# A change to a kernel

A Trainium2 kernel in raw Bass. Each change is traced through the code before it is run; then its result is given, and at the end why.

## The inputs

From the reference program:

~~~python
kernel_name = 'mk_perceiver_d1_seqx_r2_9a9650'
~~~

The reference program's inputs, by name, type and shape:

~~~text
x: float32 [16, 64, 512]
ctx_768: float32 [16, 1601, 384]
L0_xattn_ln1_g: float32 [512]
L0_xattn_ln1_b: float32 [512]
L0_xattn_ln2_g: float32 [384]
L0_xattn_ln2_b: float32 [384]
L0_xattn_Wq: float32 [512, 512]
L0_xattn_bq: float32 [512]
L0_xattn_Wk: float32 [384, 512]
L0_xattn_bk: float32 [512]
L0_xattn_Wv: float32 [384, 512]
L0_xattn_bv: float32 [512]
L0_xattn_Wo: float32 [512, 512]
L0_xattn_bo: float32 [512]
L0_attn_Wq: float32 [512, 512]
L0_attn_bq: float32 [512]
L0_attn_Wk: float32 [512, 512]
L0_attn_bk: float32 [512]
L0_attn_Wv: float32 [512, 512]
L0_attn_bv: float32 [512]
L0_attn_Wo: float32 [512, 512]
L0_attn_bo: float32 [512]
L0_attn_rel_emb: float32 [1023, 32]
L0_ffn_W1: float32 [2048, 512]
L0_ffn_b1: float32 [2048]
L0_ffn_W2: float32 [512, 2048]
L0_ffn_b2: float32 [512]
~~~

## The kernel

This version passes the check below. Parts that the changes do not touch are left out, as marked.

~~~python
from contextlib import ExitStack
import concourse.bass as bass
from concourse import mybir
F32 = mybir.dt.float32
F16 = mybir.dt.float16
BF16 = mybir.dt.bfloat16
ALU = mybir.AluOpType
ACT = mybir.ActivationFunctionType
AX = mybir.AxisListType
P = 128
def build_program(nc, A, out):
    B, L, D = A["x"].shape
    _, S, DC = A["ctx_768"].shape
    E = A["L0_xattn_Wq"].shape[1]
    ROWS = B * L
    NT = ROWS // P
    KD, KC, KE = D // P, DC // P, E // P
    FT = S // P
    TAIL = S - FT * P
    NJ = FT + 1
    NP = B // 2
    CH = 4
    NCH = (NJ + CH - 1) // CH
    NL = (NJ + 1) // 2
# ... lines 25 to 30 stand in the diff
    with ctx:
        def sb(name, shape, dt=F32):
            return ctx.enter_context(nc.sbuf_tensor(name, shape, dt))
        def sem(name):
            return ctx.enter_context(nc.semaphore(name))
        bank = [ctx.enter_context(nc.psum_tensor(f"bank{i}", [P, 512], F32)) for i in range(2)]
        s_ps = ctx.enter_context(nc.psum_tensor("s_ps", [P, 2048], F32))
        scores_ps = [s_ps[:, 0:1024], s_ps[:, 1024:2048]]
        u_ps = ctx.enter_context(nc.psum_tensor("u_ps", [P, 512], F32))
        max_ps = ctx.enter_context(nc.psum_tensor("max_ps", [P, 512], F32))
        ones_f = sb("ones_f", [P, P])
        ident_f = sb("ident_f", [P, P])
# ... lines 43 to 45 left out
        VEC = {}
# ... lines 47 to 52 left out
        NVEC = rows
# ... lines 54 to 61 left out
        t_vec = sb("t_vec", [P, KE])
        u_const = sb("u_const", [P, KC])
        c_const = sb("c_const", [P, 1])
# ... lines 65 to 68 left out
        def carve(at, shape, dt=F32):
            size = 1
            for n in shape[1:]:
                size *= n
            size *= mybir.dt.size(dt)
            assert at % 4 == 0 and at + size <= AREA, (at, size)
            v = area[0:shape[0], at // 4:(at + size + 3) // 4]
            v = v if dt == F32 else v.bitcast(dt)
            if len(shape) > 2:
                letters = "abcde"[:len(shape) - 1]
                v = v.rearrange(f"p ({' '.join(letters)}) -> p {' '.join(letters)}", **{l: n for l, n in zip(letters[1:], shape[2:])})
            return v, at + (size + 3) // 4 * 4
        at = 0
        wq, at = carve(at, [P, KD, E])
        wk, at = carve(at, [P, KC, E])
        wqT, at = carve(at, [P, KE, D])
        wkT, at = carve(at, [P, KE, DC + 1])
        wqk, at = carve(at, [P, KD, DC + 1])
# ... lines 87 to 90 left out
        vec_rows, _ = carve(at, [NVEC, P])
        xwvo, at = carve(at, [P, KC, D])
# ... lines 93 to 96 left out
        abv, _ = carve(at, [P, D])
        xvo_bias, at = carve(at, [P, D])
        F = A["L0_ffn_b1"].shape[0]
        KF = F // P
        H = D // A["L0_attn_rel_emb"].shape[1]
        DH = D // H
        HC = P // DH
        HP = H // 2
        REL = 2 * L
        MAXP = (A["L0_attn_rel_emb"].shape[0] + 1) // 2
# ... lines 107 to 112 stand in the diff
        small, at = carve(at, [P, 80])
        DENSE_BIG = at
# ... lines 115 to 121 left out
        a_sb, at = carve(at, [P, KC, ROWS])
# ... lines 123 to 126 left out
        pb, at = carve(at, [P, NK])
# ... lines 128 to 133 left out
        mx, at = carve(at, [P, NCH])
        mone, at = carve(at, [P, 1])
        mq, at = carve(at, [P, 1])
        ebias, at = carve(at, [P, 1])
        zs, at = carve(at, [P, 3])
        zt, at = carve(at, [P, 1])
        rz, at = carve(at, [P, 2])
        pT = yT_all[:, KC, :].rearrange("p (s k) -> p s k", k=P)
        NSLOT = ROWS // P
        at = 0
        awq, at = carve(at, [P, KD, D])
        awk, at = carve(at, [P, KD, D])
        awv, at = carve(at, [P, KD, D])
        awo, at = carve(at, [P, KD, D])
        cnat, at = carve(at, [P, DC])
        assert at <= DENSE_KEPT
        at = DENSE_BIG
        w1T, at = carve(at, [P, KD, F], F16)
        w2T, at = carve(at, [P, KF, D], F16)
        c2T, at = carve(at, [P, KC, P])
# ... lines 154 to 161 stand in the diff
        early_wraw = [carve(at + i * WPIECE * 4, [P, WPIECE])[0] for i in range(2)]
        ssb, at = carve(at, [P, H, L])
        psb, at = carve(at, [P, H, L])
        ptT, at = carve(at, [P, HP, P])
        ctxT, at = carve(at, [P, KD, P])
        zn, at = carve(at, [P, D])
        zh, at = carve(at, [P, KD, P], F16)
        zl, at = carve(at, [P, KD, P], F16)
        wneg, _ = carve(at, [P, WPIECE], F16)
        wter = [carve(at + (i + 1) * WPIECE * 2, [P, WPIECE], F16)[0] for i in range(3)]
        gf, at = carve(at, [P, KF, P])
        gh, at = carve(at, [P, KF, P], F16)
        gl, at = carve(at, [P, KF, P], F16)
        xb2, at = carve(at, [P, D])
        ot, at = carve(at, [P, D])
        xc, at = carve(at, [P, D])
        zc, at = carve(at, [P, D])
# ... lines 179 to 184 left out
        STAT1, MV1, VE1, RS1, STAT2, MV2, VE2, RS2 = 0, 6, 8, 9, 10, 16, 18, 19
        WSUM, WSCALE, WTHR, WNTHR, BMAX, FS, FINV, BEXP = 56, 28, 30, 32, 39, 40, 41, 42
# ... lines 187 to 192 stand in the diff
                    "wk_loaded xvo_loaded").split()
        names += ("ln_stat ln_aggr ln_var ln_rstd ln_done xT_ready yT_out").split()
        names += ("query_weights_ps query_weights_out crow_ps cq_products cq_sums cq_ready folded_ps a_ready xvo_ps "
# ... lines 196 to 200 left out
        names += ("dense_loaded rows_loaded abv_loaded zeros_done anti_ready small_ps b1_step b1_max_step "
                    "small_step small_done wsum_done wthr_ready neg_done ternary_done turned_w_ps turned_w_taken "
# ... lines 203 to 217 left out
        tb = [s_ps[:, 512 * i:512 * (i + 1)] for i in range(4)]
        xb3 = [bank[0], bank[1], max_ps]
        OUT_S = 3 * KE
        OUT_T = OUT_S + KE
# ... lines 222 to 240 left out
        def at_least(eng, semaphore, value):
            if not (isinstance(value, int) and value <= 0):
                eng.wait_ge(semaphore, value)
# ... lines 244 to 250 left out
        tbank = [bank[0], bank[1], s_ps[:, 1536:2048]]
        def wait_alone(eng, semaphore, value):
            eng.wait_ge(s["ident_ready"], 1)
            eng.wait_ge(semaphore, value)
        out_rows = out.rearrange("b l d -> (b l) d")
        def rows(t):
            return slice(t * P, (t + 1) * P) if isinstance(t, int) else bass.ds(t * P, P)
        def tile(t):
            return x_sb[:, t, :] if isinstance(t, int) else x_sb[:, bass.ds(t, 1), :].squeeze(1)
        def run_dense(eng, step):
# ... lines 261 to 267 stand in the diff
            step(NT + 1, False, False, True)
        block = ctx.enter_context(nc.Block())
        @block.sync
        def _(sp):
            sp.dma_start(wk[:, :, :], A["L0_xattn_Wk"].rearrange("(c p) e -> p c e", p=P)).then_inc(s["wk_loaded"], 16)
            sp.dma_start(wq[:, :, :], A["L0_xattn_Wq"].rearrange("(c p) e -> p c e", p=P)).then_inc(s["wq_loaded"], 16)
            for key, (r, n) in VEC.items():
                sp.dma_start(vec_rows[r:r + n, :], A["L0_" + key].rearrange("(c p) -> c p", p=P)).then_inc(s["vec_loaded"], 16)
            for t in range(NT):
                sp.dma_start(x_sb[:, t, :], A["x"].rearrange("b l d -> (b l) d")[t * P:(t + 1) * P, :]).then_inc(x_loaded[t // (NT // 2)], 16)
            def load_pair(p, k):
                b = p % 2
                for u in range(2):
                    if 2 * k < FT:
                        full = ctx_in[2 * p + u, 0:FT * P, :].rearrange("(p j) d -> p j d", j=FT)
                        sp.dma_start(raw[b][:, u, 2 * k:2 * k + 2, :], full[:, 2 * k:2 * k + 2, :]).then_inc(raw_loaded[b][k], 16)
                    else:
                        sp.dma_start(raw[b][0:TAIL, u, FT, :], ctx_in[2 * p + u, FT * P:S, :]).then_inc(raw_loaded[b][k], 16)
            def load_next(p, k):
                sp.wait_ge(s["tile_weighted"], NJ * (p - 2) + min(2 * k + 2, NJ))
# ... lines 288 to 290 left out
            sp.wait_ge(s["query_weights_ps"], 2 * KE + KD + 4)
            sp.dma_start(xwv, A["L0_xattn_Wv"].rearrange("(c p) e -> p c e", p=P)).then_inc(s["xvo_loaded"], 16)
            sp.dma_start(xwo, A["L0_xattn_Wo"].rearrange("(c p) e -> p c e", p=P)).then_inc(s["xvo_loaded"], 16)
            sp.wait_ge(s["xT_ready"], NT)
            sp.wait_ge(s["cq_sums"], NT)
            for k in range(NL):
                load_pair(1, k)
            def load_for_sum(i):
                if i >= 4:
                    sp.wait_ge(s["wsum_done"], 2 * (i - 3))
                src = w_piece(i)
                sp.dma_start(wsum_raw[:, i % 4, :].rearrange("p (c e) -> p c e", c=src.shape[1]), src).then_inc(wsum_loaded[i % 4], 16)
            sp.wait_ge(s["a_ready"], 2 * KC)
            sp.wait_ge(s["xvo_ps"], XVO_ROW + 1)
# ... lines 305 to 307 left out
            for h in range(HC):
                sp.dma_start(rel_rows[:, h, :], A["L0_attn_rel_emb"][first_rel:first_rel + REL, :]).then_inc(s["rows_loaded"], 16)
            for dst, key in ((xbo, "xattn_bo"), (abo, "attn_bo"), (fb2, "ffn_b2")):
                sp.dma_start(dst, A["L0_" + key].partition_broadcast(P)).then_inc(s["rows_loaded"], 16)
# ... lines 312 to 316 left out
            sp.wait_ge(s["wsum_done"], 2 * NW)
            for dst, key in ((awq, "attn_Wq"), (awk, "attn_Wk"), (awv, "attn_Wv"), (awo, "attn_Wo")):
                sp.dma_start(dst, A["L0_" + key].rearrange("(c p) e -> p c e", p=P)).then_inc(s["dense_loaded"], 16)
            sp.wait_ge(s["pt_taken"], len(PT_USES))
            def load_w(i):
                if i in W_BEFORE:
                    sp.wait_ge(s["ternary_done"], W_BEFORE[i] + 1)
                src = w_piece(i)
                sp.dma_start(wraw[W_BUF[i]].rearrange("p (c e) -> p c e", c=src.shape[1]), src).then_inc(wraw_loaded[W_BUF[i]], 16)
# ... lines 326 to 337 stand in the diff
                for v in range(2):
                    src = bass.AP(tensor=skew.tensor, offset=v * L * H * REL + L - 1, ap=[[H * REL - 1, L], [REL, H], [1, L]])
                    sp.dma_start(rsk[v * L:(v + 1) * L, :, :], src).then_inc(s["skew_loaded"], 16)
            def store(t):
                wait_alone(sp, s["out_ready"], t + 1)
                sp.dma_start(out_rows[rows(t), :], ot).then_inc(s["stored"], 16)
# ... lines 344 to 353 left out
            sp.wait_ge(s["stored"], 16 * NT)
        @block.gpsimd
        def _(pool):
# ... lines 357 to 361 left out
            for i in range(4):
                sl = slice(NT // 2 * (i % 2), NT // 2 * (i % 2 + 1))
                pool.wait_ge(s["ln_var"], i + 1)
                pool.tensor_tensor(ln_r[:, sl], ln_ve[:, sl], minus_half[:, 0:NT // 2], ALU.pow).then_inc(s["ln_rstd"], 1)
# ... lines 366 to 372 left out
            def norm(p, j, u):
                b, i, m = p % 2, stat_at(u, j), P if j < FT else TAIL
                pool.tensor_scalar(raw[b][0:m, u, j, :], raw[b][0:m, u, j, :], negmu[b][0:m, i:i + 1], rs[b][0:m, i:i + 1],
                                   ALU.add, ALU.mult).then_inc(s["key_normed"], 1)
# ... lines 377 to 390 left out
            pool.wait_ge(s["rows_loaded"], 16 * (HC + 3))
            pool.tensor_tensor(xbo, xbo, xvo_bias, ALU.add).then_inc(s["x_biased"], 1)
            pool.wait_ge(s["x_biased"], 1)
            def with_bias(ts):
# ... lines 395 to 402 stand in the diff
                if isinstance(t, int) and t == 0:
                    with_bias(range(1, NT))
                if att:
                    pw(VE2, RS2, t - 1, "ln2_var", "ln2_rstd")
                    pool.wait_ge(s["att_out_taken"], t)
                    at_least(pool, s["out_ready"], t - 1)
                    pool.tensor_tensor(xb2, zc, fb2, ALU.add).then_inc(s["residual2_ready"], 1)
            run_dense(pool, dense)
        @block.scalar
# ... lines 412 to 424 stand in the diff
            act.wait_ge(s["query_weights_ps"], 2 * KE + 2)
            for e in range(KE):
                act.activation(t_vec[:, e:e + 1], u_ps[:, KE + e:KE + e + 1], ACT.Identity, bias=col("xattn_bq", e), scale=1.0).then_inc(s["query_weights_out"], 1)
# ... lines 428 to 436 stand in the diff
                    act.copy(yT_all[:, :, t * P:(t + 1) * P], xb3[t % 3][:, :].rearrange("p (c r) -> p c r", c=KD)).then_inc(s["yT_out"], 1)
            def xvo_out(i, src):
                act.wait_ge(s["xvo_ps"], i + 1)
                if i == 0:
                    for e in range(KE):
                        act.activation(sv_vec[:, e:e + 1], src[:, e:e + 1], ACT.Identity, bias=col("xattn_bv", e), scale=1.0).then_inc(s["xvo_taken"], 1)
                elif i <= XVO_TURNED:
                    act.copy(wvT[:, i - 1, :], src[:, 0:DC]).then_inc(s["xvo_taken"], 1)
                elif i < XVO_ROW:
                    m = i - XVO_TURNED - 1
                    act.activation(xwvo[:, m, :], src[:, :], ACT.Identity, bias=0.0, scale=col("xattn_ln2_g", m)).then_inc(s["xvo_taken"], 1)
# ... lines 448 to 453 stand in the diff
                    act.wait_ge(wsum_loaded[i % 4], 16 * (i // 4 + 1))
                part = wsum_raw[:, i % 4, half * WPIECE // 2:(half + 1) * WPIECE // 2]
                act.activation(part, part, ACT.Abs, bias=0.0, scale=1.0, accum_out=sm(WSUM + 2 * i + half)).then_inc(s["wsum_done"], 1)
            def evacuate(p, j):
                c, m = NCH * p + j // CH, P if j < FT else TAIL
                if c == 1:
                    act.wait_ge(s["cq_sums"], NT)
                at_least(act, s["chunk_scored"], c - 1)
                for u in range(2):
                    i = 2 * (NJ * p + j) + u
                    act.wait_ge(s["key_turned"], i + 1)
                    act.copy(xT[c % 2][:, u, :, (j % CH) * P:(j % CH) * P + m],
                             tbank[i % 3][:, 0:KC * P].rearrange("p (c k) -> p c k", c=KC)[:, :, 0:m]).then_inc(s["turned_copied"], 1)
            def exps(q, part):
                act.wait_ge(s["exp_bias_ready"], q + 1)
                src, sl = ((s_ps[:, 0:CH * P], slice(0, CH * P)), (max_ps[:, 0:TAIL], slice(FT * P, NK)),
# ... lines 470 to 472 left out
            def pt_out(q, g):
# ... lines 474 to 479 left out
                act.copy(pT[0:m, o:o + n, :], max_ps[0:m, 0:n * P].rearrange("p (s k) -> p s k", k=P)).then_inc(s["pt_taken"], 1)
            def context_out(r):
                act.wait_ge(s["pt_turned"], PT_COUNT[r, NCH] + 1)
                act.copy(cT[:, :, r * P:(r + 1) * P], max_ps[:, 0:KC * P].rearrange("p (c q) -> p c q", c=KC)).then_inc(s["pt_taken"], 1)
# ... lines 484 to 503 left out
            def gelus(t, f4s):
                for f4 in f4s:
                    act.wait_ge(s["hidden_ps"], 4 * t + f4 + 1)
                    if f4 % 2 == 0:
                        at_least(act, s["gelu_low_ready%d" % (f4 // 2)], t)
                    for f in range(4):
                        act.activation(gf[:, 4 * f4 + f, :], FBANK[f4][:, f * P:(f + 1) * P], ACT.Gelu, bias=col("ffn_b1", 4 * f4 + f),
                                       scale=1.0).then_inc(s["gelu_done"], 1)
            def row_exp(t):
                act.wait_ge(s["rowsub_done"], t + 1)
                act.activation(psb, ssb, ACT.Exp, bias=0.0, scale=1.0).then_inc(s["rowexp_done"], 1)
# ... lines 515 to 521 stand in the diff
                at_least(act, s["v_ps"], t)
                act.copy(yT.rearrange("p a b -> p (a b)"), ws[:, :]).then_inc(s["yT_taken"], 1)
            def q_out(t):
                act.wait_ge(s["q_ps"], t + 1)
                for m in range(KD):
# ... lines 527 to 546 stand in the diff
                act.copy(zh.rearrange("p a b -> p (a b)"), ww[:, :]).then_inc(s["z_high_ready"], 1)
            def turned_out(t, place):
                if not isinstance(t, int) or t > 1:
                    return
                for g in TURN_AT[t].get(place, []):
                    act.wait_ge(s["turned_w_ps"], g + 1)
                    i, half = g // 2, g % 2
                    src = u_ps[:, :].bitcast(F16)
                    if i < NW // 2:
                        act.copy(w1T[:, 2 * half:2 * half + 2, 4 * i * P:4 * (i + 1) * P], src.rearrange("p (o f) -> p o f", o=2)).then_inc(s["turned_w_taken"], 1)
                    else:
                        act.copy(w2T[:, 8 * half:8 * half + 8, (i - 4) * P:(i - 3) * P], src.rearrange("p (f o) -> p f o", f=8)).then_inc(s["turned_w_taken"], 1)
            def dense(t, proj, att, ffn):
# ... lines 560 to 570 left out
                    row_exp(t - 1)
                if proj:
                    q_out(t)
# ... lines 574 to 580 stand in the diff
                for place in ("att_turn", "values", "att_values", "att_o"):
                    turned_out(t, place)
            run_dense(act, dense)
# ... lines 584 to 591 stand in the diff
                    ins = pe.transpose(tb[e][:, c * P:(c + 1) * P], wk[:, c, e * P:(e + 1) * P], ident_f[:, :])
                ins.then_inc(s["query_weights_ps"], 1)
            pe.wait_ge(s["wq_loaded"], 16)
            for e in range(KE):
                pe.wait_ge(s["query_weights_out"], e + 1)
# ... lines 597 to 602 stand in the diff
                    for c in range(kk):
                        ins = pe.matmul(u_ps[:, KE * n + e:KE * n + e + 1], w[:, c, e * P:(e + 1) * P], col(vec_key, c),
                                        start=(c == 0), stop=(c == kk - 1))
                ins.then_inc(s["query_weights_ps"], 1)
            pe.wait_ge(s["query_weights_out"], OUT_S)
            for c in range(KD):
# ... lines 609 to 622 stand in the diff
                    at_least(pe, s["yT_out"], t - 2)
# ... lines 624 to 629 stand in the diff
                    ins = pe.matmul(tb[3][:, c * P:(c + 1) * P], wqk[:, c, DC:DC + 1].to_broadcast([P, P]), ident_f[:, :], start=True, stop=True)
                ins.then_inc(s["crow_ps"], 1)
            def fold(h, m, dst):
                if m == 0:
                    pe.wait_ge(s["yT_out"], NT // 2 * (h + 1))
                    pe.wait_ge(s["query_weights_out"], OUT_C)
                for c in range(KD):
                    ins = pe.matmul(dst[:, :], wqk[:, c, m * P:(m + 1) * P], yT_all[:, c, h * 512:(h + 1) * 512], start=(c == 0), stop=(c == KD - 1))
                ins.then_inc(s["folded_ps"], 1)
# ... lines 639 to 656 left out
            def extra(j):
                kind, i = EXTRA[j]
                dst = (u_ps, max_ps)[j % 2]
                if kind == "fold":
                    if i >= 2:
                        pe.wait_ge(s["a_ready"], KC + i - 1)
                    fold(1, i, dst)
                else:
                    if i < 2:
                        pe.wait_ge(s["a_ready"], KC + i + 2)
# ... lines 667 to 677 stand in the diff
                    pe.wait_ge(s["yT_out"], NT)
                for u in range(2):
                    i = 2 * (NJ * p + j) + u
                    if i == 2:
                        pe.wait_ge(s["cq_sums"], NT)
# ... lines 683 to 686 left out
                    at_least(pe, s["turned_copied"], i - 2)
# ... lines 688 to 690 left out
            def scores(p, ch):
                x = xT[(NCH * p + ch) % 2]
                n = CH * P if ch < NCH - 1 else TAIL
                if ch == 0 and p in (0, NP // 2):
                    pe.wait_ge(s["a_ready"], KC * (1 + p // (NP // 2)))
# ... lines 696 to 759 left out
            def small_sums():
                pe.wait_ge(s["anti_ready"], 1)
                pe.wait_ge(s["rows_loaded"], 16 * (HC + 3))
                pe.matmul(wr[:, 0:REL], rel_rows.rearrange("r h d -> r (h d)"), anti_f[:, :], start=True, stop=True).then_inc(s["small_ps"], 1)
                pe.wait_ge(s["wsum_done"], 2 * NW)
                pe.matmul(ww[:, 0:2 * NW], ones_f[:, :], sm(WSUM, 2 * NW), start=True, stop=True).then_inc(s["small_ps"], 1)
                pe.wait_ge(s["b1_step"], 1)
                pe.transpose(gbank[0][0:1, 0:P], sm(BMAX), ident_f[:, :]).then_inc(s["small_ps"], 1)
                pe.wait_ge(s["b1_step"], 2)
                pe.matmul(gbank[1][:, 0:2], ones_f[0:1, :], small[0:1, 44:46], start=True, stop=True).then_inc(s["small_ps"], 1)
            def turn_w(t, place):
                if not isinstance(t, int) or t > 1:
                    return
                for g in TURN_AT[t].get(place, []):
                    i, half = g // 2, g % 2
                    pe.wait_ge(s["ternary_done"], i + 1)
                    at_least(pe, s["turned_w_taken"], g)
                    for b in range(8):
                        at = (b % 4) * D + (2 * half + b // 4) * P if i < NW // 2 else (8 * half + b) * P
                        ins = pe.transpose(u_ps[:, b * P // 2:(b + 1) * P // 2].bitcast(F16), wter[i % 3][:, at:at + P], ident_h[:, :])
                    ins.then_inc(s["turned_w_ps"], 1)
            def xattn_o(t):
                pe.wait_ge(s["context_tile_ready"], t + 1)
                at_least(pe, s["att_out_taken"], t - 1)
                for c in range(KC):
# ... lines 785 to 797 stand in the diff
                    if f4 == 0:
                        pe.wait_ge(s["z_low_ready"], t + 1)
# ... lines 800 to 807 left out
            def att_turn(t):
                pe.wait_ge(s["probs_ready"], t + 1)
                for i in range(2):
                    for q in range(4):
                        hp = 4 * i + q
# ... lines 813 to 819 left out
            def ffn_out(t, quarters):
                half = quarters[0] // 2
                pe.wait_ge(s["gelu_low_ready%d" % half], t + 1)
                if quarters[0] == 0:
                    at_least(pe, s["out_ready"], t)
                for f in range(KF // 4 * quarters[0], KF // 4 * (quarters[-1] + 1)):
                    for g in (gh, gl):
                        ins = pe.matmul(u_ps[:, :], g[:, f, :], w2T[:, f, :], start=(f == 0 and g is gh), stop=(f == KF - 1 and g is gl))
                if quarters[-1] == 3:
# ... lines 829 to 841 stand in the diff
                    pe.wait_ge(s["gelu_done"], KF * (t - 2) + (12 if w is awq else 16))
                for m in range(KD):
                    for c in range(KD):
# ... lines 845 to 865 stand in the diff
                for c in range(KD):
                    ins = pe.transpose(ww[:, c * P:(c + 1) * P], zn[:, c * P:(c + 1) * P], ident_f[:, :])
                ins.then_inc(s["z_turned"], 1)
            def dense(t, proj, att, ffn):
# ... lines 870 to 887 left out
                if ffn:
                    ffn_in(t - 2, [3])
# ... lines 890 to 896 stand in the diff
                    turn_w(t, "k")
                if ffn:
# ... lines 899 to 901 left out
                if proj:
                    relative(t)
# ... lines 904 to 910 stand in the diff
                    values(t)
                turn_w(t, "values")
# ... lines 913 to 924 left out
        def _(dve):
            def stats(w):
# ... lines 927 to 938 left out
                if j % 2 or j == NJ - 1:
# ... lines 940 to 942 left out
                    dve.tensor_scalar(ve[b][:, sl], mv[b][:, sl, 1], EPS, None, ALU.add).then_inc(s["var_ready"], 1)
                    dve.tensor_scalar(negmu[b][:, sl], mv[b][:, sl, 0], -1.0, None, ALU.mult).then_inc(s["negmu_ready"], 1)
            dve.wait_ge(s["vec_turned"], 1)
            dve.tensor_copy(vec[:, :], max_ps[:, 0:NVEC]).then_inc(s["vec_ready"], 1)
            dve.tensor_scalar(vec_s[:, :], max_ps[:, 0:NVEC], SCALE, None, ALU.mult).then_inc(s["vec_ready"], 1)
            for u in range(2):
                dve.memset(mv[u][:, :, :], 1.0).then_inc(s["padding_set"], 1)
            def row_stats(i, h):
                src = (x_sb, y)[i]
                half = range(NT // 2 * h, NT // 2 * (h + 1))
# ... lines 953 to 963 left out
            def row_norm(i, h):
                src = (x_sb, y)[i]
# ... lines 966 to 983 left out
            def query_constants():
                dve.wait_ge(s["crow_ps"], 1)
                dve.wait_ge(s["ln_done"], 2 * NT)
                for t in range(NT):
                    at_least(dve, s["cq_sums"], t)
                    dve.tensor_tensor_reduce(yw, y[:, t, :], tb[3][:, :], 1.0, 0.0, ALU.mult, ALU.add, cq[:, t:t + 1]).then_inc(s["cq_sums"], 1)
                dve.wait_ge(s["cq_sums"], NT)
                dve.wait_ge(s["query_weights_out"], OUT_C)
                dve.tensor_scalar(cq[:, :], cq[:, :], c_const[:, :], SCALE, ALU.add, ALU.mult).then_inc(s["cq_ready"], 1)
# ... lines 993 to 1017 left out
            def context(r):
# ... lines 1019 to 1021 left out
                dve.tensor_scalar(cnat, u_ps[:, 0:DC], rz[:, r % 2:r % 2 + 1], None, ALU.mult).then_inc(s["context_scaled"], 1)
# ... lines 1023 to 1046 left out
            def link(ins):
                chain[0] += 1
                ins.then_inc(s["small_step"], 1)
                dve.wait_ge(s["small_step"], chain[0])
            def small_values():
                dve.wait_ge(s["small_ps"], 3)
                dve.tensor_reduce(small[0:1, 44:45], gbank[0][0:1, 0:P], AX.X, ALU.max).then_inc(s["b1_max_step"], 1)
                dve.tensor_reduce(small[0:1, 45:46], gbank[0][0:1, 0:P], AX.X, ALU.max).then_inc(s["b1_max_step"], 1)
                dve.wait_ge(s["b1_max_step"], 2)
                dve.tensor_scalar(ksc[:, :], vec[:, VEC["attn_bk"][0]:VEC["attn_bk"][0] + KD], DH ** -0.5, None, ALU.mult).then_inc(s["b1_step"], 1)
                for w in range(2):
                    link(dve.tensor_reduce(sm(WSCALE + w), ww[:, NW * w:NW * (w + 1)], AX.X, ALU.add))
                link(dve.tensor_scalar(sm(WTHR, 2), sm(WSCALE, 2), 1.0 / (F * D), 1e-8, ALU.mult, ALU.max))
# ... lines 1060 to 1062 left out
                dve.wait_ge(s["small_ps"], 4)
                INT = mybir.dt.int32
                link(dve.tensor_scalar(sm(BEXP), gbank[1][:, 0:1], float(D), None, ALU.add))
# ... lines 1066 to 1075 stand in the diff
                at_least(dve, s["ternary_done"], i)
                dve.tensor_scalar(wneg, wraw[W_BUF[i]], sm(WNTHR + i // 4), None, ALU.is_lt).then_inc(s["neg_done"], 1)
                dve.wait_ge(s["neg_done"], i + 1)
                at_least(dve, s["turned_w_ps"], 2 * (i - 2))
# ... lines 1080 to 1082 left out
            dve.tensor_reduce(sm(BMAX), vec[:, VEC["ffn_b1"][0]:VEC["ffn_b1"][0] + KF], AX.X, ALU.max, apply_absolute_value=True).then_inc(s["b1_step"], 1)
            def context_tile(t):
                at_least(dve, s["xattn_ps"], t)
                src = cT[:, :, t * P:(t + 1) * P] if isinstance(t, int) else cT[:, :, bass.ds(t * P, P)]
                dve.tensor_copy(c2T, src).then_inc(s["context_tile_ready"], 1)
            def layer_norm(t, src, dst, stat, mvc, vec_, rsc, names):
                a, b, c_, d_, e_ = names
                dve.bn_stats(sm(stat, 6), src).then_inc(s[a], 1)
# ... lines 1091 to 1093 left out
                dve.tensor_scalar(sm(vec_), sm(mvc + 1), EPS, None, ALU.add).then_inc(s[c_], 1)
                dve.wait_ge(s[d_], t + 1)
                dve.tensor_scalar(dst, src, sm(mvc), sm(rsc), ALU.subtract, ALU.mult).then_inc(s[e_], 1)
# ... lines 1097 to 1103 stand in the diff
                dve.wait_ge(s["radd_done"], t + 1)
                dve.tensor_reduce(rows16[:, 0, :], ssb, AX.X, ALU.max).then_inc(s["rowmax_done"], 1)
                dve.wait_ge(s["rowmax_done"], t + 1)
                dve.tensor_tensor(ssb, ssb, rows16[:, 0, :].unsqueeze(2).to_broadcast([P, H, L]), ALU.subtract).then_inc(s["rowsub_done"], 1)
            def softmax_b(t):
                dve.wait_ge(s["rowexp_done"], t + 1)
                dve.tensor_reduce(rows16[:, 1, :], psb, AX.X, ALU.add).then_inc(s["rowsum_done"], 1)
# ... lines 1111 to 1119 left out
                dve.tensor_tensor(psb, psb, rows16[:, 4, :].unsqueeze(2).to_broadcast([P, H, L]), ALU.mult).then_inc(s["probs_ready"], 1)
            def x1(t):
                dve.wait_ge(s["x_biased"], t + 2)
                dve.wait_ge(s["xattn_ps"], t + 1)
                dve.tensor_tensor(xc, tile(t), ws[:, :], ALU.add).then_inc(s["xattn_taken"], 1)
                dve.wait_ge(s["xattn_taken"], t + 1)
                dve.tensor_tensor(tile(t), xc, abo, ALU.add).then_inc(s["residual_ready"], 1)
                layer_norm(t, xc, yn, STAT1, MV1, VE1, RS1, ("ln1_stats", "ln1_moments", "ln1_var", "ln1_rstd", "y_ready"))
            def x2(t):
# ... lines 1129 to 1131 left out
                dve.tensor_tensor(zc, tile(t), ws[:, :], ALU.add).then_inc(s["att_out_taken"], 1)
                dve.wait_ge(s["att_out_taken"], t + 1)
                layer_norm(t, zc, zn, STAT2, MV2, VE2, RS2, ("ln2_stats", "ln2_moments", "ln2_var", "ln2_rstd", "z_ready"))
            def gelu_parts(t, half):
                sl = slice(KF // 2 * half, KF // 2 * (half + 1))
                dve.wait_ge(s["gelu_done"], KF * t + KF // 2 * (half + 1))
                if half == 0:
                    at_least(dve, s["ffn_out_ps"], t)
                dve.tensor_scalar(gh[:, sl, :], gf[:, sl, :], sm(FS), None, ALU.mult).then_inc(s["gelu_high_ready"], 1)
                dve.wait_ge(s["gelu_high_ready"], 2 * t + half + 1)
# ... lines 1142 to 1162 stand in the diff
            def result(t):
                dve.wait_ge(s["ffn_out_ps"], t + 1)
                dve.wait_ge(s["residual2_ready"], t + 1)
                at_least(dve, s["stored"], 16 * t)
                dve.scalar_tensor_tensor(out=ot, in0=u_ps[:, :], scalar=sm(FINV), in1=xb2, op0=ALU.mult, op1=ALU.add).then_inc(s["out_ready"], 1)
            def dense(t, proj, att, ffn):
# ... lines 1169 to 1188 left out
                if first == 1:
                    ternary(6)
# ... lines 1191 to 1198 stand in the diff
                    ternary(2)
                    ternary(3)
# ... lines 1201 to 1222 left out
~~~

## The check

Each version is built for the chip and then run in the instruction-level simulator with its race detector on. The run must end, and the outputs must be finite and agree with the reference within bounds. A version can fail by a data race, a semaphore race, a deadlock, NaN or inf, wrong values, a read of memory that it has not written, or a refusal by the build. The simulator fills memory that was never written with NaN and refuses most reads of bytes that still belong to an earlier tile.

## Change 1, to the kernel above

~~~diff
--- before.py
+++ after.py
@@ -25,6 +25,7 @@
     LEAD = 4
     NB = (NJ + 1) // 2
     NK = FT * P + TAIL
+    WARM = 20
     SCALE = float(E) ** -0.5
     EPS = 1e-5
     ctx = ExitStack()
@@ -107,6 +108,7 @@
         rows16, _ = carve(at, [P, 5, H])
         rel_rows, at = carve(at, [REL, HC, DH])
         relbd, at = carve(at, [P, HC, REL])
+        relT = relbd[:, 0, :]
         xbo, at = carve(at, [P, D])
         abo, at = carve(at, [P, D])
         fb2, at = carve(at, [P, D])
@@ -154,8 +156,8 @@
         yn, at = carve(at, [P, D])
         yT, at = carve(at, [P, KD, P])
         q2T, at = carve(at, [P, KD, P])
-        kbd, at = carve(at, [P, KD, 2, HC, L])
-        vbd, at = carve(at, [P, HP, 2, 2, DH])
+        k2T, at = carve(at, [P, KD, P])
+        v2, at = carve(at, [P, 2, D // 2])
         anti_f, _ = carve(at, [P, P])
         gs, at = carve(at, [P, H, REL])
         rsk, at = carve(at, [P, H, L])
@@ -187,6 +189,7 @@
         ksc = sm(48, KD)
         skew = nc.dram_tensor("skew", (P, H * REL), F32, kind="Internal").ap()
         ws, wr, ww = bank[0], bank[1], max_ps
+        hbank = [s_ps[:, 512 * i:512 * (i + 1)] for i in range(HC)]
         gbank = [scores_ps[1][:, 0:512], scores_ps[1][:, 512:1024]]
         names = []
         names += ("consts_ready ident_ready padding_set vec_loaded vec_turned vec_ready wq_loaded "
@@ -261,7 +264,7 @@
             step(0, True, False, False)
             step(1, True, True, False)
             step(2, True, True, True)
-            with eng.Fori(3, NT - 1) as t:
+            for t in range(3, NT - 1):
                 step(t, True, True, True)
             step(NT - 1, True, True, True)
             step(NT, False, True, True)
@@ -326,12 +329,15 @@
             for i in range(4):
                 load_w(i)
             sp.wait_ge(s["x_biased"], 1)
-            sp.dma_start(abv, A["L0_attn_bv"].partition_broadcast(P)).then_inc(s["abv_loaded"], 16)
+            for o in range(2):
+                half = A["L0_attn_bv"].rearrange("(c o n) -> o c n", o=2, n=P)[o]
+                sp.dma_start(abv[o * L:(o + 1) * L, 0:D // 2].rearrange("p (c n) -> p c n", n=P),
+                             half.partition_broadcast(L)).then_inc(s["abv_loaded"], 16)
             for i in range(4, 6):
                 load_w(i)
             def skew_store(t):
                 at_least(sp, s["radd_done"], t)
-                sp.wait_ge(s["relative_taken"], KD * (t + 1))
+                sp.wait_ge(s["relative_taken"], HC * (t + 1))
                 sp.dma_start(skew, gs.rearrange("p h r -> p (h r)")).then_inc(s["skew_stored"], 16)
             def skew_load(t):
                 sp.wait_ge(s["skew_stored"], 16 * (t + 1))
@@ -395,8 +401,6 @@
                 for t in ts:
                     pool.tensor_tensor(x_sb[:, t, :], x_sb[:, t, :], xbo, ALU.add).then_inc(s["x_biased"], 1)
             with_bias([0])
-            pool.memset(kbd, 0.0).then_inc(s["zeros_done"], 1)
-            pool.memset(vbd, 0.0).then_inc(s["zeros_done"], 1)
             def dense(t, proj, att, ffn):
                 if proj:
                     pw(VE1, RS1, t, "ln1_var", "ln1_rstd")
@@ -412,13 +416,13 @@
         def _(act):
             act.wait_ge(s["ident_ready"], 1)
             act.copy(ident_h[:, :], ident_f[:, :]).then_inc(s["ident_ready"], 1)
-            act.wait_ge(s["vec_ready"], 2)
             for e in range(KE):
                 act.wait_ge(s["query_weights_ps"], e + 1)
                 act.copy(wkT[:, e, 0:DC], tb[e][:, 0:DC]).then_inc(s["query_weights_out"], 1)
             for e in range(KE):
                 act.wait_ge(s["query_weights_ps"], KE + e + 1)
                 act.copy(wqT[:, e, :], tb[e]).then_inc(s["query_weights_out"], 1)
+            act.wait_ge(s["vec_ready"], 2)
             act.wait_ge(s["query_weights_ps"], 2 * KE + 2)
             for e in range(KE):
                 act.activation(wkT[:, e, DC:DC + 1], u_ps[:, e:e + 1], ACT.Identity, bias=col("xattn_bk", e), scale=1.0).then_inc(s["query_weights_out"], 1)
@@ -428,9 +432,6 @@
             for c in range(KD):
                 act.wait_ge(s["query_weights_ps"], 2 * KE + 3 + c)
                 act.activation(wqk[:, c, :], tb[c][:, 0:DC + 1], ACT.Identity, bias=0.0, scale=col("xattn_ln1_g", c)).then_inc(s["query_weights_out"], 1)
-            act.wait_ge(s["query_weights_ps"], 2 * KE + KD + 4)
-            act.copy(u_const[:, :], u_ps[:, 8:8 + KC]).then_inc(s["query_weights_out"], 1)
-            act.copy(c_const[:, :], u_ps[:, 16:17]).then_inc(s["query_weights_out"], 1)
             def rows_out(h):
                 for t in range(NT // 2 * h, NT // 2 * (h + 1)):
                     act.wait_ge(s["xT_ready"], t + 1)
@@ -448,6 +449,9 @@
                 else:
                     act.copy(xvo_bias, src[:, :]).then_inc(s["xvo_taken"], 1)
             rows_out(0)
+            act.wait_ge(s["query_weights_ps"], 2 * KE + KD + 4)
+            act.copy(u_const[:, :], u_ps[:, 8:8 + KC]).then_inc(s["query_weights_out"], 1)
+            act.copy(c_const[:, :], u_ps[:, 16:17]).then_inc(s["query_weights_out"], 1)
             rows_out(1)
             def magnitude(i, half):
                 if half == 0:
@@ -515,7 +519,7 @@
             def pt_out(t):
                 for i in range(2):
                     act.wait_ge(s["probs_turned"], 2 * t + i + 1)
-                    at_least(act, s["values_ps"], 2 * t)
+                    at_least(act, s["values_ps"], t)
                     act.copy(ptT[:, 4 * i:4 * i + 4, :].rearrange("p a b -> p (a b)"), gbank[i]).then_inc(s["probs_taken"], 1)
             def yT_out(t):
                 act.wait_ge(s["y_turned"], t + 1)
@@ -527,20 +531,16 @@
                     act.activation(q2T[:, m, :], wr[:, m * P:(m + 1) * P], ACT.Identity, bias=col("attn_bq", m), scale=1.0).then_inc(s["q_taken"], 1)
             def k_out(t):
                 if isinstance(t, int) and t == 0:
-                    act.wait_ge(s["zeros_done"], 2)
                     act.wait_ge(s["small_done"], 1)
                 act.wait_ge(s["k_ps"], t + 1)
                 for m in range(KD):
-                    for h in range(HC):
-                        act.activation(kbd[h * DH:(h + 1) * DH, m, :, h, :],
-                                       ww[h * DH:(h + 1) * DH, m * P:(m + 1) * P].rearrange("p (b j) -> p b j", b=2), ACT.Identity,
-                                       bias=ksc[h * DH:(h + 1) * DH, m:m + 1], scale=DH ** -0.5).then_inc(s["k_taken"], 1)
-            def g_out(t, cs):
-                for c in cs:
-                    act.wait_ge(s["relative_ps"], KD * t + c + 1)
-                    if c == cs[0]:
-                        at_least(act, s["skew_stored"], 16 * t)
-                    act.copy(gs[:, HC * c:HC * (c + 1), :].rearrange("p a b -> p (a b)"), gbank[c % 2]).then_inc(s["relative_taken"], 1)
+                    act.activation(k2T[:, m, :], ww[:, m * P:(m + 1) * P], ACT.Identity, bias=ksc[:, m:m + 1],
+                                   scale=DH ** -0.5).then_inc(s["k_taken"], 1)
+            def g_out(t):
+                act.wait_ge(s["relative_ps"], t + 1)
+                at_least(act, s["skew_stored"], 16 * t)
+                for h in (2, 3, 0, 1):
+                    act.copy(gs[:, KD * h:KD * (h + 1), :].rearrange("p a b -> p (a b)"), hbank[h]).then_inc(s["relative_taken"], 1)
             def z_out(t):
                 act.wait_ge(s["z_turned"], t + 1)
                 at_least(act, s["hidden_ps"], 4 * t)
@@ -574,7 +574,7 @@
                     turned_out(t, "q")
                     k_out(t)
                     turned_out(t, "k")
-                    g_out(t, range(KD))
+                    g_out(t)
                 turned_out(t, "relative")
                 if att:
                     pt_out(t - 1)
@@ -584,8 +584,8 @@
         @block.tensor
         def _(pe):
             pe.wait_ge(s["ident_ready"], 2)
-            pe.wait_ge(s["vec_loaded"], 16 * len(VEC))
-            pe.transpose(max_ps[:, 0:NVEC], vec_rows[:, :], ident_f[0:NVEC, 0:NVEC]).then_inc(s["vec_turned"], 1)
+            for i in range(WARM):
+                pe.transpose(u_ps[:, i % 4 * P:(i % 4 + 1) * P], ident_f[:, :], ident_f[:, :])
             pe.wait_ge(s["wk_loaded"], 16)
             for e in range(KE):
                 for c in range(KC):
@@ -597,6 +597,8 @@
                 for c in range(KD):
                     ins = pe.transpose(tb[e][:, c * P:(c + 1) * P], wq[:, c, e * P:(e + 1) * P], ident_f[:, :])
                 ins.then_inc(s["query_weights_ps"], 1)
+            pe.wait_ge(s["vec_loaded"], 16 * len(VEC))
+            pe.transpose(max_ps[:, 0:NVEC], vec_rows[:, :], ident_f[0:NVEC, 0:NVEC]).then_inc(s["vec_turned"], 1)
             pe.wait_ge(s["vec_ready"], 2)
             for n, (w, vec_key, kk) in enumerate(((wk, "xattn_ln2_b", KC), (wq, "xattn_ln1_b", KD))):
                 for e in range(KE):
@@ -609,14 +611,6 @@
                 for e in range(KE):
                     ins = pe.matmul(tb[c][:, 0:DC + 1], wqT[:, e, c * P:(c + 1) * P], wkT[:, e, :], start=(e == 0), stop=(e == KE - 1))
                 ins.then_inc(s["query_weights_ps"], 1)
-            pe.wait_ge(s["query_weights_out"], OUT_T)
-            for m in range(KC):
-                for e in range(KE):
-                    ins = pe.matmul(u_ps[:, 8 + m:9 + m], wkT[:, e, m * P:(m + 1) * P], t_vec[:, e:e + 1], start=(e == 0), stop=(e == KE - 1))
-            ins.then_inc(s["query_weights_ps"], 1)
-            for e in range(KE):
-                ins = pe.matmul(u_ps[:, 16:17], t_vec[:, e:e + 1].to_broadcast([P, P]), wkT[:, e, DC:DC + 1], start=(e == 0), stop=(e == KE - 1))
-            ins.then_inc(s["query_weights_ps"], 1)
             def turn_rows(h):
                 for t in range(NT // 2 * h, NT // 2 * (h + 1)):
                     pe.wait_ge(s["ln_done"], NT + t + 1)
@@ -624,6 +618,15 @@
                     for c in range(KD):
                         ins = pe.transpose(xb3[t % 3][:, c * P:(c + 1) * P], y[:, t, c * P:(c + 1) * P], ident_f[:, :])
                     ins.then_inc(s["xT_ready"], 1)
+            def query_constants():
+                pe.wait_ge(s["query_weights_out"], OUT_T)
+                for m in range(KC):
+                    for e in range(KE):
+                        ins = pe.matmul(u_ps[:, 8 + m:9 + m], wkT[:, e, m * P:(m + 1) * P], t_vec[:, e:e + 1], start=(e == 0), stop=(e == KE - 1))
+                ins.then_inc(s["query_weights_ps"], 1)
+                for e in range(KE):
+                    ins = pe.matmul(u_ps[:, 16:17], t_vec[:, e:e + 1].to_broadcast([P, P]), wkT[:, e, DC:DC + 1], start=(e == 0), stop=(e == KE - 1))
+                ins.then_inc(s["query_weights_ps"], 1)
             def const_row():
                 pe.wait_ge(s["query_weights_out"], OUT_T + KD)
                 for c in range(KD):
@@ -667,11 +670,13 @@
                     else:
                         pe.wait_ge(s["xvo_taken"], WO_OUT + i - 2)
                     xvo(i, dst)
+            turn_rows(0)
+            query_constants()
             const_row()
-            turn_rows(0)
-            for m in range(KC):
-                fold(0, m, tb[m])
+            fold(0, 0, tb[0])
+            fold(0, 1, tb[1])
             turn_rows(1)
+            fold(0, 2, tb[2])
             def turn(p, j):
                 b, m, g = p % 2, P if j < FT else TAIL, j // 2
                 if p == 0 and j == 0:
@@ -785,13 +790,15 @@
                     ins = pe.matmul(ws[:, :], c2T[:, c, :], xwvo[:, c, :], start=(c == 0), stop=(c == KC - 1))
                 ins.then_inc(s["xattn_ps"], 1)
             def att_scores(t):
-                pe.wait_ge(s["k_taken"], KD * HC * (t + 1))
+                pe.wait_ge(s["k_taken"], KD * (t + 1))
                 pe.wait_ge(s["q_taken"], KD * (t + 1))
-                at_least(pe, s["values_taken"], 4 * t)
+                at_least(pe, s["values_taken"], t)
+                at_least(pe, s["probs_taken"], 2 * t)
                 for c in range(KD):
                     for v in range(2):
-                        ins = pe.matmul(scores_ps[0][v * L:(v + 1) * L, c * HC * L:(c + 1) * HC * L], q2T[:, c, v * L:(v + 1) * L],
-                                        kbd[:, c, v, :, :].rearrange("p h j -> p (h j)"), start=True, stop=True)
+                        for h in range(HC):
+                            ins = pe.matmul(hbank[h][v * L:(v + 1) * L, c * L:(c + 1) * L], q2T[h * DH:(h + 1) * DH, c, v * L:(v + 1) * L],
+                                            k2T[h * DH:(h + 1) * DH, c, v * L:(v + 1) * L], start=True, stop=True)
                 ins.then_inc(s["att_scores_ps"], 1)
             def ffn_in(t, f4s):
                 for f4 in f4s:
@@ -829,13 +836,15 @@
                     ins.then_inc(s["ffn_out_ps"], 1)
             def att_values(t):
                 pe.wait_ge(s["probs_taken"], 2 * (t + 1))
-                pe.wait_ge(s["v_taken"], 4 * (t + 1))
-                for i in range(2):
-                    for q in range(4):
-                        hp = 4 * i + q
-                        ins = pe.matmul(scores_ps[0][:, hp * P:(hp + 1) * P], vbd[:, hp, :, :, :].rearrange("p a b c -> p (a b c)"), ptT[:, hp, :],
-                                        start=True, stop=True)
-                    ins.then_inc(s["values_ps"], 1)
+                pe.wait_ge(s["v_taken"], t + 1)
+                for c2 in range(KD // 2):
+                    for v in range(2):
+                        for h in range(HC):
+                            for o in range(2):
+                                ins = pe.matmul(hbank[o][h * DH:(h + 1) * DH, c2 * P + v * L:c2 * P + (v + 1) * L],
+                                                v2[o * L:(o + 1) * L, v, c2 * P + h * DH:c2 * P + (h + 1) * DH],
+                                                ptT[o * L:(o + 1) * L, 2 * h + c2, v * L:(v + 1) * L], start=True, stop=True)
+                ins.then_inc(s["values_ps"], 1)
             def q_or_k(t, dst, w, done, ffn):
                 pe.wait_ge(s["yT_taken"], t + 1)
                 if ffn:
@@ -845,21 +854,27 @@
                         ins = pe.matmul(dst[:, m * P:(m + 1) * P], w[:, c, m * P:(m + 1) * P], yT[:, c, :], start=(c == 0), stop=(c == KD - 1))
                 ins.then_inc(s[done], 1)
             def att_o(t):
-                pe.wait_ge(s["values_taken"], 4 * (t + 1))
+                pe.wait_ge(s["values_taken"], t + 1)
                 for c in range(KD):
                     ins = pe.matmul(ws[:, :], ctxT[:, c, :], awo[:, c, :], start=(c == 0), stop=(c == KD - 1))
                 ins.then_inc(s["att_out_ps"], 1)
             def relative(t):
                 pe.wait_ge(s["q_taken"], KD * (t + 1))
+                at_least(pe, s["clip_done"], t)
                 at_least(pe, s["probs_taken"], 2 * (t - 1))
                 for c in range(KD):
-                    if c >= 2:
-                        pe.wait_ge(s["relative_taken"], KD * t + c - 1)
-                    pe.matmul(gbank[c % 2], q2T[:, c, :], relbd.rearrange("p h r -> p (h r)"), start=True, stop=True).then_inc(s["relative_ps"], 1)
+                    for h in range(HC):
+                        ins = pe.matmul(hbank[h][:, c * REL:(c + 1) * REL], q2T[h * DH:(h + 1) * DH, c, :], relT[h * DH:(h + 1) * DH, :],
+                                        start=True, stop=True)
+                ins.then_inc(s["relative_ps"], 1)
             def values(t):
                 pe.wait_ge(s["q_taken"], KD * (t + 1))
-                for c in range(KD):
-                    ins = pe.matmul(wr[:, :], yT[:, c, :], awv[:, c, :], start=(c == 0), stop=(c == KD - 1))
+                for v in range(2):
+                    for c in range(KD):
+                        w = awv[:, c, :].rearrange("p (c o n) -> p o c n", o=2, n=P)
+                        for o in range(2):
+                            ins = pe.matmul(wr[o * L:(o + 1) * L, v * (D // 2):(v + 1) * (D // 2)], yT[:, c, v * L:(v + 1) * L], w[:, o, :, :],
+                                            start=(c == 0), stop=(c == KD - 1))
                 ins.then_inc(s["v_ps"], 1)
             def z_turn(t):
                 pe.wait_ge(s["z_ready"], t + 1)
@@ -890,7 +905,7 @@
                 if proj:
                     if isinstance(t, int) and t == 0:
                         pe.wait_ge(s["small_done"], 1)
-                    at_least(pe, s["v_taken"], 4 * t)
+                    at_least(pe, s["v_taken"], t)
                     q_or_k(t, wr, awq, "q_ps", ffn)
                     turn_w(t, "q")
                     q_or_k(t, ww, awk, "k_ps", ffn)
@@ -904,7 +919,7 @@
                 turn_w(t, "relative")
                 if att:
                     if proj:
-                        pe.wait_ge(s["relative_taken"], KD * (t + 1))
+                        pe.wait_ge(s["relative_taken"], HC * t + 2)
                     att_turn(t - 1)
                 turn_w(t, "att_turn")
                 if proj and ffn:
@@ -1066,10 +1081,7 @@
                 link(dve.tensor_scalar(sm(BEXP).bitcast(INT), sm(BEXP).bitcast(INT), 0x7F800000, None, ALU.bitwise_and))
                 link(dve.tensor_scalar(sm(FS).bitcast(INT), sm(BEXP).bitcast(INT), -1.0, float((127 + 14 + 127) << 23), ALU.mult, ALU.add))
                 link(dve.tensor_scalar(sm(FINV).bitcast(INT), sm(BEXP).bitcast(INT), 1.0, float(-(14 << 23)), ALU.mult, ALU.add))
-                link(dve.memset(relbd, 0.0))
-                for h in range(HC - 1):
-                    link(dve.tensor_copy(relbd[h * DH:(h + 1) * DH, h, :], wr[h * DH:(h + 1) * DH, 0:REL]))
-                dve.tensor_copy(relbd[(HC - 1) * DH:, HC - 1, :], wr[(HC - 1) * DH:, 0:REL]).then_inc(s["small_done"], 1)
+                dve.tensor_copy(relT, wr[:, 0:REL]).then_inc(s["small_done"], 1)
             def ternary(i):
                 dve.wait_ge(s["wthr_ready"], 2)
                 dve.wait_ge(wraw_loaded[W_BUF[i]], 16 * (W_BUF[:i + 1].count(W_BUF[i])))
@@ -1097,7 +1109,7 @@
             def softmax_a(t):
                 dve.wait_ge(s["att_scores_ps"], t + 1)
                 at_least(dve, s["rowexp_done"], t)
-                dve.tensor_scalar(ssb.rearrange("p a b -> p (a b)"), scores_ps[0][:, :], 1e5, -1e5, ALU.min, ALU.max).then_inc(s["clip_done"], 1)
+                dve.tensor_scalar(ssb.rearrange("p (h c) b -> p h (c b)", h=HC), s_ps[:, :].rearrange("p (h n) -> p h n", h=HC)[:, :, 0:KD * L], 1e5, -1e5, ALU.min, ALU.max).then_inc(s["clip_done"], 1)
                 dve.wait_ge(s["clip_done"], t + 1)
                 dve.wait_ge(s["skew_loaded"], 32 * (t + 1))
                 dve.tensor_tensor(ssb, ssb, rsk, ALU.add).then_inc(s["radd_done"], 1)
@@ -1142,21 +1154,13 @@
                 dve.scalar_tensor_tensor(out=gl[:, sl, :], in0=gf[:, sl, :], scalar=sm(FS), in1=gh[:, sl, :], op0=ALU.mult,
                                          op1=ALU.subtract).then_inc(s["gelu_low_ready%d" % half], 1)
             def ctx_out(t):
-                dve.wait_ge(s["values_ps"], 2 * (t + 1))
-                pv = scores_ps[0][:, :].rearrange("p (hc two r) -> p two hc r", two=2, r=P)
-                for v in range(2):
-                    for b2 in range(2):
-                        dve.tensor_copy(ctxT[v * L:(v + 1) * L, :, b2 * L:(b2 + 1) * L],
-                                        pv[b2 * L:(b2 + 1) * L, v, :, b2 * L:(b2 + 1) * L]).then_inc(s["values_taken"], 1)
+                dve.wait_ge(s["values_ps"], t + 1)
+                dve.tensor_copy(ctxT.rearrange("p (c o) r -> p o c r", o=2),
+                                s_ps[:, 0:1024].rearrange("p (o x) -> p o x", o=2)[:, :, 0:2 * P].rearrange("p o (c r) -> p o c r", r=P)).then_inc(s["values_taken"], 1)
             def v_out(t):
                 dve.wait_ge(s["v_ps"], t + 1)
-                src = wr[:, :].rearrange("p (hp v d) -> p hp v d", v=2, d=DH)
-                bias = abv.rearrange("p (hp v d) -> p hp v d", v=2, d=DH)
-                for v in range(2):
-                    for b2 in range(2):
-                        r = slice(b2 * L, (b2 + 1) * L)
-                        dve.tensor_tensor(vbd[v * L:(v + 1) * L, :, b2, v, :], src[r, :, v, :], bias[r, :, v, :],
-                                          ALU.add).then_inc(s["v_taken"], 1)
+                dve.tensor_tensor(v2, wr[:, :].rearrange("p (v x) -> p v x", v=2), abv[:, 0:D // 2].unsqueeze(1).to_broadcast([P, 2, D // 2]),
+                                  ALU.add).then_inc(s["v_taken"], 1)
             def z_low(t):
                 dve.wait_ge(s["z_high_ready"], t + 1)
                 dve.tensor_tensor(zl.rearrange("p a b -> p (a b)"), ww[:, :], zh.rearrange("p a b -> p (a b)"), ALU.subtract).then_inc(s["z_low_ready"], 1)
@@ -1191,8 +1195,7 @@
                 if att:
                     ctx_out(t - 1)
                 if first == 0:
-                    dve.wait_ge(s["zeros_done"], 2)
-                    dve.wait_ge(s["abv_loaded"], 16)
+                    dve.wait_ge(s["abv_loaded"], 32)
                 if proj:
                     v_out(t)
                 if first == 0:
~~~

### Trace

1. The hunks in the diff's order.
- `WARM = 20` is added. `relT = relbd[:, 0, :]`.
- `kbd` and `vbd` are replaced by `k2T` and `v2`; later carves move down.
- `hbank` names the four banks of `s_ps`.
- `Fori(3, NT - 1)` becomes a Python range.
- `abv` is loaded in two halves. The skew store waits `HC * (t + 1)`. The pool zeroing goes.
- ACT: the `vec_ready` wait and the `u_const`/`c_const` copies move. `pt_out`, `k_out` and `g_out` take new counts.
- PE: warm transposes are added; the vec transpose, constants, folds and row turns are reordered. Scores, values, relative and V projection are rewritten.
- DVE: `relT` copy, clip view, `ctx_out`, `v_out` and `abv_loaded` 32.

2. Shapes. Old scores used `KD*HC*L` = 1024 columns, and `gbank` held `HC*REL` = 512 with `REL = 2L`. That gives L=64, REL=128, HC=4, DH=32, D=512, KD=4, H=16 and HP=8. `tb[c][:, 0:DC + 1]` fits one bank with KC=3.

3. Startup, PE. Warm transposes write `u_ps`; its later writers are on the same queue, where matmuls complete in order. The vec transpose still precedes `wait_ge(vec_ready, 2)` and the bias matmuls. Could ACT use `col` too early? Only `act.copy` lies before its moved wait. Closed.

4. Startup cycle? PE runs `turn_rows(0)`, constants, `const_row`, two folds, `turn_rows(1)`, fold 2. ACT runs `rows_out(0)`, constant copies, `rows_out(1)`. Turn t waits `yT_out` t-2, so turns 0 to 3 need only ACT's first group. `fold(0,0)` waits `yT_out` 4 and `OUT_C`, both produced before `rows_out(1)`. Turns 4 to 7 need `ln_done`, which `query_constants` on DVE awaits in full as well. The part of DVE that follows is left out; no printed line closes a cycle.

5. Startup banks. `query_constants` waits `OUT_T` before writing `u_ps`, so the `t_vec` reads are done. `const_row` waits `OUT_T + KD`, freeing `tb[0..3]` before the folds. `turn_rows(0)` writes `max_ps` at t=2 after `vec_ready` 2.

6. Head order. Slot = h*KD + c in `gs`, and in `ssb` through `"p (h c) b -> p h (c b)"`. The two agree. Paired transposes put slot 2hp+o at partition half o; with c = 2*c2+o, hp = 2h+c2, matching `ptT[..., 2 * h + c2, ...]`.

7. V. The weight column is c2*256 + o*128 + n, written at `wr[o*L.., v*256..]`. `v2[o half, v, c2*P + h*DH]` is head (2*c2+o)*4+h. `abv` takes the same `(c o n)` split, two DMAs of 16 against a wait of 32. `ctxT` takes chunk c2*2+o from bank o. The values agree.

8. `relT`: `wr[:, 0:REL]` holds the table repeated for each of the four 32-row groups, so `relT[h*DH:(h+1)*DH]` is right for each head. `small_done` still guards `wr`.

9. Row tiles. The Trainium skill's PSUM page says different row tiles must not write one bank at once. Scores and relative send row tile h to `hbank[h]`; values sends rows o*64 to `hbank[o]`. Output partitions start at 0, 32, 64 or 96. Legal, and no pair collides.

10. Accumulation in `values`: o=0 and o=1 interleave over c in one bank, but on partitions 0-63 and 64-127. A start flag clears the bank only on the quadrants written, by the same page. v=1 begins after v=0 ends. Its moving operand is a 3-D view of 2×128 for 256 output columns, within the size limit.

11. Middle trip, t=4. `relative(4)` waits `clip_done` 4 (scores of tile 3 read) and `probs_taken` 6. `g_out` copies banks 2 and 3 first; PE waits `relative_taken` 18, then `att_turn(3)` writes banks 2 and 3. `att_values(3)` waits `probs_taken` 8, which ACT raises after all four copies of `g_out(4)`, and ScalarE is strict FIFO. `att_scores(4)` waits `values_taken` 4 and `probs_taken` 8. All reads of the four banks are covered.

12. First trip, t=0. `att` is false, so the `relative_taken` wait is skipped. `att_scores(0)` waits `k_taken` 4 and `q_taken` 4 only; the rest are 0. `g_out(0)` follows `k_out(0)` on ACT. Can scores(0) overwrite banks under that copy? The PE lines that place `att_scores` are left out. Between them stand `turn_w(0, "relative")`, `"att_turn"` and `"values"`, waiting `turned_w_taken` g for each turn g that `TURN_AT` gives them. ACT raises those for these places only after `g_out(0)`. Two such turns would order it; `TURN_AT` is left out, so this remains open.

13. FFN banks. `q_or_k` waits `gelu_done` 12 for `wr` and 16 for `ww`, so the earlier hidden blocks are evacuated before `relative` runs. Where blocks 0 and 1 are written, and their waits other than block 0's on `z_low_ready`, are left out.

14. Counts. `k_taken` 4 per tile; `v_taken`, `values_ps`, `values_taken` and `relative_ps` 1; `relative_taken` 4 in the skew wait. All match their increments. The removed `zeros_done` waits guarded only removed memsets. The last trips, t=NT-1, NT and NT+1, use the same formulas, and the range gives integers as the peeled steps do.

15. Memory. `kbd` 8 KiB and `vbd` 4 KiB become 2 KiB each, so the space sum shrinks. Every byte of `k2T`, `v2` and the used half of `abv` is written before it is read.

16. Weighing. Mapping, counts and steady-state ordering hold. The riskiest access is `att_scores(0)` on `hbank`; its likely order comes through `at_least(pe, s["turned_w_taken"], g)`, which the printed lines do not fully settle. The forecast is a pass, with a data race as the main alternative.

Verdict before the run: it passes the check (chance of passing: 60 in 100).

### Result

The version passed the check.

## Why change 1 passed

A near version deadlocked:

~~~text
DeadlockException: Deadlock detected!
simulate(): machine quiescent with 53 timeline(s) still parked — deadlock:
  core 0 I-2153: parked on SemWait { wait: SyncWait { sync_type: semaphore, id: 115, ant_name: Some("yT_out"), wait_mode: sem_ge_imm, wait_value: Some(1), wait_reg: None }, receive_overhead_ns: 29 }
  core 0 I-374: parked on SemWait { wait: SyncWait { sync_type: semaphore, id: 129, ant_name: Some("var_ready"), wait_mode: sem_ge_imm, wait_value: Some(3), wait_reg: None }, receive_overhead_ns: 35 }
[cut]
~~~

From that version to this one:

~~~diff
--- before.py
+++ after.py
@@ -433,7 +433,4 @@
                 act.wait_ge(s["query_weights_ps"], 2 * KE + 3 + c)
                 act.activation(wqk[:, c, :], tb[c][:, 0:DC + 1], ACT.Identity, bias=0.0, scale=col("xattn_ln1_g", c)).then_inc(s["query_weights_out"], 1)
-            act.wait_ge(s["query_weights_ps"], 2 * KE + KD + 4)
-            act.copy(u_const[:, :], u_ps[:, 8:8 + KC]).then_inc(s["query_weights_out"], 1)
-            act.copy(c_const[:, :], u_ps[:, 16:17]).then_inc(s["query_weights_out"], 1)
             def rows_out(h):
                 for t in range(NT // 2 * h, NT // 2 * (h + 1)):
@@ -453,4 +450,7 @@
                     act.copy(xvo_bias, src[:, :]).then_inc(s["xvo_taken"], 1)
             rows_out(0)
+            act.wait_ge(s["query_weights_ps"], 2 * KE + KD + 4)
+            act.copy(u_const[:, :], u_ps[:, 8:8 + KC]).then_inc(s["query_weights_out"], 1)
+            act.copy(c_const[:, :], u_ps[:, 16:17]).then_inc(s["query_weights_out"], 1)
             rows_out(1)
             def magnitude(i, half):
~~~

The easiest place to break was startup order between PE and ACT. PE now runs `turn_rows(0)` before `query_constants()`. Before the constants, `query_weights_ps` stands at 2*KE + KD + 2; the last two increments come from `query_constants()`. In `turn_rows`, `at_least(pe, s["yT_out"], t - 2)` makes row turn t=3 need `yT_out` 1, which only ACT's `rows_out(0)` raises.

The near version kept `act.wait_ge(s["query_weights_ps"], 2 * KE + KD + 4)` before `rows_out(0)`. ACT waited for PE's constants while PE waited for ACT's first row copy: a cycle. The message shows PE's side of it as I-2153 parked on `yT_out` with `wait_value: Some(1)`, the value for t=3; ACT's side is not among the printed lines and follows from the code. The `var_ready` 3 entry, I-374, is likely downstream of it.

Here `rows_out(0)` stands before that wait. Its copies need only `xT_ready`, so PE finishes turns 0 to 3, reaches the constants and brings the count to 2*KE + KD + 4. ACT then copies `u_const` and `c_const`, and `rows_out(1)` follows. The rule is from the code: each engine's block issues in program order, so a wait must not precede the instruction whose increment its producer needs.

The trace in hindsight. The forecast was right. Step 4 decided it: it listed both queues in order and found that turns 0 to 3 need only `rows_out(0)`, which now precedes the copies. Step 4 rested partly on left-out DVE lines, step 12 on the left-out PE lines and `TURN_AT`, and step 13 on the left-out FFN waits. The result settles these for the simulator: no cycle, and no race reported at `att_scores(0)` on `hbank` or in the FFN banks. Step 16 called `att_scores(0)` the riskiest place, while the near run shows the startup handshake was the fragile one; step 4 had closed it. The chip was not run.

To carry over. When work on one engine moves behind a ping-pong loop with another engine, move the consumer's wait for that work behind its own half of the loop, and check the first trip whose back-pressure wait is above zero (here t=3).
